# A change to a kernel

A Trainium2 kernel in Tile for eight cores. Each change is traced through the code before it is run; then its result is given, and at the end why.

## The inputs

From the reference program:

~~~python
kernel_name = 'mk_conv_preact_d1_conv_nhwc1024_a5e183'
_drawn_inputs = setup_float32
def setup_float32(seed: int = 0):
    np.random.seed(seed)
    _w = jnp.asarray
    def _rec_inputs():
        import jax
        import jax.numpy as jnp
        _gk = jax.random.key(0)
        x = -0.0002928 + 1 * jax.random.normal(jax.random.fold_in(_gk, 1), (2, 16, 128, 1024), jnp.float32)
        return x
    x = _rec_inputs()
    def _L0_conv_setup():
        import jax, jax.numpy as jnp
        import numpy as np
        EMBED_DIM = 1024
        NUM_HEADS = 16
        LB_HEADS = 8
        LA_HEADS = 8
        HEAD_DIM = EMBED_DIM // NUM_HEADS
        def _masked_attention(xf, Wq, Wk, Wv, lookahead):
            q = jnp.einsum('bnd,hed->bhne', xf, Wq)
            k = jnp.einsum('bnd,hed->bhne', xf, Wk)
            v = jnp.einsum('bnd,hed->bhne', xf, Wv)
            scale = 1.0 / jnp.sqrt(jnp.asarray(q.shape[-1], q.dtype))
            s = jnp.einsum('bhqe,bhke->bhqk', q, k) * scale
            n = s.shape[-1]
            i = jnp.arange(n)
            mask = i[:, None] <= i[None, :] if lookahead else i[:, None] >= i[None, :]
            s = jnp.where(mask, s, jnp.finfo(s.dtype).min)
            p = jax.nn.softmax(s, axis=-1)
            return jnp.einsum('bhqk,bhke->bhqe', p, v)
        key = jax.random.key(0)
        ks = jax.random.split(key, 8)
        B, T, F, D = (2, 16, 128, EMBED_DIM)
        def xavier(k, shape):
            fan_out, fan_in = (shape[-2], shape[-1])
            lim = float(np.sqrt(6.0 / (fan_in + fan_out)))
            return jax.random.uniform(k, shape, jnp.float32, -lim, lim)
        return {'x': jax.random.normal(ks[0], (B, T, F, D), jnp.float32), 'Wq_lb': xavier(ks[1], (LB_HEADS, HEAD_DIM, D)), 'Wk_lb': xavier(ks[2], (LB_HEADS, HEAD_DIM, D)), 'Wv_lb': xavier(ks[3], (LB_HEADS, HEAD_DIM, D)), 'Wq_la': xavier(ks[4], (LA_HEADS, HEAD_DIM, D)), 'Wk_la': xavier(ks[5], (LA_HEADS, HEAD_DIM, D)), 'Wv_la': xavier(ks[6], (LA_HEADS, HEAD_DIM, D)), 'Wo': xavier(ks[7], (D, D))}
    _L0_conv_all = _L0_conv_setup()
    _L0_conv_in = {k: v for k, v in _L0_conv_all.items() if k in ('Wq_lb', 'Wk_lb', 'Wv_lb', 'Wq_la', 'Wk_la', 'Wv_la', 'Wo', )}
    del _L0_conv_all
    return {
        "x": x,
        "L0_conv_Wq_lb": _L0_conv_in["Wq_lb"],
        "L0_conv_Wk_lb": _L0_conv_in["Wk_lb"],
        "L0_conv_Wv_lb": _L0_conv_in["Wv_lb"],
        "L0_conv_Wq_la": _L0_conv_in["Wq_la"],
        "L0_conv_Wk_la": _L0_conv_in["Wk_la"],
        "L0_conv_Wv_la": _L0_conv_in["Wv_la"],
        "L0_conv_Wo": _L0_conv_in["Wo"],
    }
def setup_float32(seed=0):
    import zlib
    import numpy as np
    out = dict(_drawn_inputs(seed))
    spreads = {}
    factors = {}
    for name, (base, spread) in spreads.items():
        noise = np.random.default_rng([zlib.crc32(name.encode()), seed]).standard_normal(out[name].shape)
        drawn = base * np.exp(spread * noise) if base else spread * noise
        out[name] = jnp.asarray(drawn.astype(out[name].dtype))
    for name, factor in factors.items():
        out[name] = (out[name] * factor).astype(out[name].dtype)
    return out
def setup_inputs():
    return {k: jnp.asarray(v).astype(jnp.bfloat16) for k, v in setup_float32(0).items()}
~~~

## The kernel

This version passes the check below.

~~~python
from concourse import bass, mybir
from concourse.masks import make_identity
BF = mybir.dt.bfloat16
F32 = mybir.dt.float32
ACT = mybir.ActivationFunctionType
OP = mybir.AluOpType
GROUPS = [list(range(8))]
def input_shard_spec():
    spec = {"x": ("core_a", None, None, None)}
    for w in ("Wq", "Wk", "Wv"):
        for side in ("lb", "la"):
            spec[f"L0_conv_{w}_{side}"] = (("core_b", "hbm"), None, None)
    return spec
def kernel(tc, ins, outs):
    nc = tc.nc
    x = ins["x"]
    out = outs[0]
    xf = x[0].rearrange("t p d -> (t p) d")
    with (
        tc.sbuf_pool(name="const", bufs=1) as const,
        tc.sbuf_pool(name="big", bufs=1) as big,
        tc.sbuf_pool(name="work", bufs=1) as work,
        tc.psum_pool(name="ps", bufs=1) as ps,
    ):
        ident = const.tile([128, 128], BF, name="ident")
        make_identity(nc, ident[:])
        gavg = const.tile([128, 128], F32, name="gavg")
        nc.vector.memset(gavg[:], 0.0)
        for g in range(4):
            nc.vector.memset(gavg[32 * g : 32 * g + 32, 32 * g : 32 * g + 32], 1.0 / 32.0)
        mhalf = const.tile([128, 1], F32, name="mhalf")
        nc.vector.memset(mhalf[:], -0.5)
        wT = {}
        for w, side in (("Wk", "lb"), ("Wq", "lb")):
            wT[w, side] = big.tile([128, 8, 128], BF, name=f"{w}{side}")
            nc.sync.dma_start_transpose(
                out=wT[w, side][:], in_=ins[f"L0_conv_{w}_{side}"].rearrange("h e d -> (h e) d")
            )
        xT = [big.tile([128, 2048], BF, name=f"xT{c}") for c in range(8)]
        for c in range(8):
            nc.sync.dma_start_transpose(out=xT[c][:], in_=xf[:, 128 * c : 128 * c + 128])
        wvT = big.tile([128, 8, 256], BF, name="wvT")
        for s, side in enumerate(("lb", "la")):
            nc.sync.dma_start_transpose(
                out=wvT[:, :, 128 * s : 128 * s + 128],
                in_=ins[f"L0_conv_Wv_{side}"].rearrange("h e d -> (h e) d"),
            )
        for w, side in (("Wk", "la"), ("Wq", "la")):
            wT[w, side] = big.tile([128, 8, 128], BF, name=f"{w}{side}")
            nc.sync.dma_start_transpose(
                out=wT[w, side][:], in_=ins[f"L0_conv_{w}_{side}"].rearrange("h e d -> (h e) d")
            )
        woT = big.tile([128, 8, 1024], BF, name="woT")
        nc.sync.dma_start_transpose(out=woT[:], in_=ins["L0_conv_Wo"][:, :])
        xres = big.tile([128, 2, 2, 1024], BF, name="xres")
        pid = nc.sync.partition_id()
        for t in range(2):
            for hh in range(2):
                src = x[0, bass.ds((pid % 4) * 2 + (8 * t + hh), 1), :, :]
                nc.sync.dma_start(
                    out=xres[64 * hh : 64 * hh + 64, t, :, :],
                    in_=src.rearrange("o (g j) f -> j (o g) f", g=2),
                )
        kT = [big.tile([128, 2048], BF, name=f"kT{t}") for t in range(2)]
        qT = [big.tile([128, 2048], BF, name=f"qT{t}") for t in range(2)]
        sA = [ps.tile([128, 2, 512], F32, name="s", bufs=2) for _ in range(2)]
        oA = [ps.tile([128, 512], F32, name="o", bufs=2) for _ in range(2)]
        gA = ps.tile([128, 512], F32, name="g", bufs=2)
        accs = [sA[0][:, 0, :], sA[0][:, 1, :], sA[1][:, 0, :], sA[1][:, 1, :], oA[0][:], oA[1][:], gA[:]]
        jobs = [("Wk", 0), ("Wq", 0), ("Wk", 1), ("Wq", 1), ("Wk", 2), ("Wq", 2), ("Wk", 3)]
        stat_ps = ps.tile([128, 8, 2], F32, name="g", bufs=2)
        junk = work.tile([128, 1024], BF, name="junk")
        for c in range(8):
            st = work.tile([128, 2, 6], F32, name="st", bufs=3)
            mv = work.tile([128, 2], F32, name="mv", bufs=3)
            sm = work.tile([128, 2], F32, name="sm", bufs=3)
            for i in range(2):
                nc.vector.bn_stats(out=st[:, i, :], in_=xT[c][:, 512 * i : 512 * i + 512])
            nc.scalar.activation(junk[:], xT[c][:, 1024:2048], ACT.Square, accum_out=sm[:, 1:2])
            nc.scalar.activation(junk[:], xT[c][:, 1024:2048], ACT.Identity, accum_out=sm[:, 0:1])
            nc.vector.bn_aggr(out=mv[:], in_=st[:])
            cmb = work.tile([128, 2], F32, name="cmb", bufs=3)
            nc.vector.scalar_tensor_tensor(
                out=mv[:, 1:2], in0=mv[:, 0:1], scalar=mv[:, 0:1], in1=mv[:, 1:2], op0=OP.mult, op1=OP.add
            )
            nc.vector.tensor_scalar(out=mv[:], in0=mv[:], scalar1=0.5, scalar2=None, op0=OP.mult)
            nc.vector.scalar_tensor_tensor(
                out=cmb[:], in0=sm[:], scalar=1.0 / 2048.0, in1=mv[:], op0=OP.mult, op1=OP.add
            )
            nc.tensor.matmul(stat_ps[:, c, :], gavg[:], cmb[:], start=True, stop=True)
            gs = work.tile([128, 4], F32, name="gs", bufs=3)
            nc.vector.tensor_copy(gs[:, 0:2], stat_ps[:, c, :])
            nc.vector.tensor_scalar(
                out=gs[:, 2:3], in0=gs[:, 0:1], scalar1=gs[:, 0:1], scalar2=None, op0=OP.mult
            )
            nc.vector.scalar_tensor_tensor(
                out=gs[:, 1:2], in0=gs[:, 1:2], scalar=1e-5, in1=gs[:, 2:3], op0=OP.add, op1=OP.subtract
            )
            nc.gpsimd.tensor_tensor(out=gs[:, 2:3], in0=gs[:, 1:2], in1=mhalf[:], op=OP.pow)
            nc.vector.scalar_tensor_tensor(
                out=gs[:, 3:4], in0=gs[:, 0:1], scalar=-1.0, in1=gs[:, 2:3], op0=OP.mult, op1=OP.mult
            )
            nc.vector.tensor_scalar(
                out=xT[c][:, 0:1024], in0=xT[c][:, 0:1024], scalar1=gs[:, 2:3], scalar2=gs[:, 3:4],
                op0=OP.mult, op1=OP.add,
            )
            nc.gpsimd.tensor_scalar(
                out=xT[c][:, 1024:2048], in0=xT[c][:, 1024:2048], scalar1=gs[:, 2:3], scalar2=gs[:, 3:4],
                op0=OP.mult, op1=OP.add,
            )
            for (w, n), acc in zip(jobs, accs):
                nc.tensor.matmul(
                    acc, wT[w, "lb"][:, c, :], xT[c][:, 512 * n : 512 * n + 512], start=c == 0, stop=c == 7
                )
        for i, ((w, n), acc) in enumerate(zip(jobs, accs)):
            dst = (kT if w == "Wk" else qT)[0][:, 512 * n : 512 * n + 512]
            if i % 2 == 0:
                nc.scalar.copy(dst, acc)
            else:
                nc.vector.tensor_copy(dst, acc)
        def project(w, t, n):
            acc = ps.tile([128, 512], F32, name="g", bufs=2)
            for c in range(8):
                nc.tensor.matmul(
                    acc[:], wT[w, ("lb", "la")[t]][:, c, :], xT[c][:, 512 * n : 512 * n + 512],
                    start=c == 0, stop=c == 7,
                )
            nc.vector.tensor_copy((kT if w == "Wk" else qT)[t][:, 512 * n : 512 * n + 512], acc[:])
        vv = [big.tile([128, 4, 65], BF, name=f"v{i}") for i in range(16)]
        for i in range(16):
            nc.gpsimd.memset(vv[i][:, :, 64:65], 1.0)
        def project_v(i):
            acc = ps.tile([128, 512], F32, name="g", bufs=2)
            for c in range(8):
                nc.tensor.matmul(
                    acc[:, 0:256], xT[c][:, 128 * i : 128 * i + 128], wvT[:, c, :], start=c == 0, stop=c == 7
                )
            nc.vector.tensor_copy(vv[i][:, :, 0:64], acc[:, 0:256].rearrange("p (h e) -> p h e", h=4))
        rec = big.tile([128, 16, 4], F32, name="rec")
        oT = [[big.tile([128, 8, 2, 64], BF, name=f"oT{t}{g}") for g in range(2)] for t in range(2)]
        def attend(t, qc):
            o = [ps.tile([128, 512], F32, name="o", bufs=2) for _ in range(2)]
            kts = list(range(0, 4 * qc + 4)) if t == 0 else list(range(4 * qc, 16))
            first = [True, True]
            plan = []
            for kt in kts:
                i = kt - 4 * qc
                if 0 <= i < 4:
                    lo, hi = (128 * i, 512) if t == 0 else (0, 128 * i + 128)
                else:
                    lo, hi = 0, 512
                plan.append((kt, i, lo, hi))
            for kt, i, lo, hi in plan:
                s = ps.tile([128, 2, 512], F32, name="s", bufs=2)
                for h in range(2):
                    nc.tensor.matmul(
                        s[:, h, lo:hi],
                        kT[t][64 * h : 64 * h + 64, 128 * kt : 128 * kt + 128],
                        qT[t][64 * h : 64 * h + 64, 512 * qc + lo : 512 * qc + hi],
                        start=True, stop=True,
                    )
                p = work.tile([128, 2, 512], BF, name="p", bufs=6)
                nc.scalar.activation(p[:, :, lo:hi], s[:, :, lo:hi], ACT.Exp, scale=0.125)
                if 0 <= i < 4:
                    d = 128 * i
                    sgn = 1 if t == 0 else -1
                    nc.gpsimd.affine_select(
                        out=p[:, :, d : d + 128], in_=p[:, :, d : d + 128], pattern=[[0, 2], [sgn, 128]],
                        compare_op=OP.is_ge, fill=0.0, base=0, channel_multiplier=-sgn,
                    )
                    z = None
                    if t == 0 and i % 2 == 1:
                        z = d - 128
                    if t == 1 and i % 2 == 0:
                        z = d + 128
                    if z is not None:
                        nc.gpsimd.memset(p[:, :, z : z + 128], 0.0)
                for h in range(2):
                    for m in range(2):
                        if 256 * m >= hi or 256 * m + 256 <= lo:
                            continue
                        for par in range(2):
                            gidx = 2 * m + par
                            nc.tensor.matmul(
                                o[h][:, 65 * gidx : 65 * gidx + 65],
                                p[:, h, 256 * m + par : 256 * m + 256 : 2],
                                vv[kt][:, 2 * t + h, :],
                                start=first[h], stop=kt == kts[-1], skip_group_check=True,
                            )
                            first[h] = False
            for h in range(2):
                ov = o[h][:, 0:260].rearrange("p (g e) -> p g e", g=4)
                r = rec[:, (t * 4 + qc) * 2 + h, :]
                nc.vector.reciprocal(r, ov[:, :, 64])
                on = work.tile([128, 4, 64], BF, name="on", bufs=4)
                nc.vector.tensor_tensor(
                    out=on[:], in0=ov[:, :, 0:64], in1=r.unsqueeze(2).broadcast_to([128, 4, 64]), op=OP.mult
                )
                tp = ps.tile([128, 2, 128], BF, name="g", bufs=2)
                for m in range(2):
                    nc.tensor.transpose(
                        tp[:, m, :], on[:, 2 * m : 2 * m + 2, :].rearrange("p g e -> p (g e)"), ident[:]
                    )
                j0 = 32 * (qc % 2)
                nc.vector.tensor_copy(
                    oT[t][qc // 2][:, :, h, j0 : j0 + 32].rearrange("p k j -> p j k"),
                    tp[:].rearrange("p m (j k) -> p (m j) k", k=8),
                )
        send = [[big.tile([128, 1024], BF, name=f"send{t}{g}") for g in range(2)] for t in range(2)]
        def output(t, g):
            for n in range(2):
                acc = ps.tile([128, 512], F32, name="g", bufs=2)
                for k in range(8):
                    nc.tensor.matmul(
                        acc[:], oT[t][g][:, k, :, :].rearrange("p h j -> p (h j)"),
                        woT[:, k, 512 * n : 512 * n + 512], start=k == 0, stop=k == 7,
                    )
                nc.vector.tensor_tensor(
                    out=send[t][g][:, 512 * n : 512 * n + 512], in0=acc[:],
                    in1=xres[:, t, g, 512 * n : 512 * n + 512], op=OP.add,
                )
        recv = [[big.tile([128, 8, 1024], BF, name=f"recv{t}{g}") for g in range(2)] for t in range(2)]
        def gather(cc, sem, t, g):
            n = cc.remote_dma_broadcast_einops(
                recv[t][g][:], send[t][g][:], remote_sem=sem, repeat="R p f -> S p R f"
            )
            cc.wait_inc(sem, n, acquire=[recv[t][g][:]])
            for b in range(2):
                for hh in range(2):
                    o4 = out[b, 8 * t : 8 * t + 8, 64 * g : 64 * g + 64, :].rearrange("(c h) j f -> h j c f", h=2)
                    nc.sync.dma_start(
                        out=o4[hh], in_=recv[t][g][64 * hh : 64 * hh + 64, 4 * b : 4 * b + 4, :]
                    )
        with tc.collective(
            replica_groups=GROUPS, shared_outs=[recv[t][g][:] for t in range(2) for g in range(2)], sems=4
        ) as cc:
            for qc in range(4):
                for i in range(4 * qc, 4 * qc + 4):
                    project_v(i)
                if qc == 3:
                    project("Wq", 0, 3)
                attend(0, qc)
                if qc % 2 == 1:
                    output(0, qc // 2)
                    gather(cc, cc.sems[qc // 2], 0, qc // 2)
                if qc == 0:
                    pass
            for n in range(4):
                project("Wk", 1, n)
            for n in range(4):
                project("Wq", 1, n)
            for qc in range(4):
                attend(1, qc)
                if qc % 2 == 1:
                    output(1, qc // 2)
                    gather(cc, cc.sems[2 + qc // 2], 1, qc // 2)
~~~

## The check

Each version is built for the chip and then run in the instruction-level simulator with its race detector on. The run must end, and the outputs must be finite and agree with the reference within bounds. A version can fail by a data race, a semaphore race, a deadlock, NaN or inf, wrong values, a read of memory that it has not written, or a refusal by the build. The simulator fills memory that was never written with NaN and refuses most reads of bytes that still belong to an earlier tile. Tile gives a tile its slot at its first write; tiles of one tag take their slots in the order in which the code first writes them, while other ready work may be reordered; a deadlock over slots is found when the kernel is built.

## Change 1, to the kernel above

~~~diff
--- before.py
+++ after.py
@@ -1,16 +1,45 @@
+from collections import deque
 from concourse import bass, mybir
 from concourse.masks import make_identity
 BF = mybir.dt.bfloat16
 F32 = mybir.dt.float32
 ACT = mybir.ActivationFunctionType
 OP = mybir.AluOpType
+ENG = mybir.EngineType
 GROUPS = [list(range(8))]
+SIDES = ("lb", "la")
+NS = 896
 def input_shard_spec():
     spec = {"x": ("core_a", None, None, None)}
     for w in ("Wq", "Wk", "Wv"):
-        for side in ("lb", "la"):
+        for side in SIDES:
             spec[f"L0_conv_{w}_{side}"] = (("core_b", "hbm"), None, None)
     return spec
+class Filler:
+    def __init__(self):
+        self.items = deque()
+        self.cost = 0.0
+    def add(self, name, gen, cost, front=False):
+        item = [name, gen, cost]
+        (self.items.appendleft if front else self.items.append)(item)
+        self.cost += cost
+    def _step(self):
+        item = self.items[0]
+        try:
+            c = next(item[1])
+            item[2] -= c
+            self.cost -= c
+            return c
+        except StopIteration:
+            self.cost -= item[2]
+            self.items.popleft()
+            return 0.0
+    def pull(self, budget):
+        while budget > 0 and self.items:
+            budget -= self._step()
+    def require(self, name):
+        while any(i[0] == name for i in self.items):
+            self._step()
 def kernel(tc, ins, outs):
     nc = tc.nc
     x = ins["x"]
@@ -22,145 +51,191 @@
         tc.sbuf_pool(name="work", bufs=1) as work,
         tc.psum_pool(name="ps", bufs=1) as ps,
     ):
-        ident = const.tile([128, 128], BF, name="ident")
-        make_identity(nc, ident[:])
-        gavg = const.tile([128, 128], F32, name="gavg")
-        nc.vector.memset(gavg[:], 0.0)
-        for g in range(4):
-            nc.vector.memset(gavg[32 * g : 32 * g + 32, 32 * g : 32 * g + 32], 1.0 / 32.0)
-        mhalf = const.tile([128, 1], F32, name="mhalf")
-        nc.vector.memset(mhalf[:], -0.5)
+        def w2(name):
+            return ins[f"L0_conv_{name}"].rearrange("h e d -> (h e) d")
         wT = {}
-        for w, side in (("Wk", "lb"), ("Wq", "lb")):
-            wT[w, side] = big.tile([128, 8, 128], BF, name=f"{w}{side}")
-            nc.sync.dma_start_transpose(
-                out=wT[w, side][:], in_=ins[f"L0_conv_{w}_{side}"].rearrange("h e d -> (h e) d")
-            )
+        def load_w(w, t):
+            wT[w, t] = big.tile([128, 8, 128], BF, name=f"{w}{t}")
+            nc.sync.dma_start_transpose(out=wT[w, t][:], in_=w2(f"{w}_{SIDES[t]}"))
         xT = [big.tile([128, 2048], BF, name=f"xT{c}") for c in range(8)]
-        for c in range(8):
+        def load_x(c):
             nc.sync.dma_start_transpose(out=xT[c][:], in_=xf[:, 128 * c : 128 * c + 128])
-        wvT = big.tile([128, 8, 256], BF, name="wvT")
-        for s, side in enumerate(("lb", "la")):
-            nc.sync.dma_start_transpose(
-                out=wvT[:, :, 128 * s : 128 * s + 128],
-                in_=ins[f"L0_conv_Wv_{side}"].rearrange("h e d -> (h e) d"),
-            )
-        for w, side in (("Wk", "la"), ("Wq", "la")):
-            wT[w, side] = big.tile([128, 8, 128], BF, name=f"{w}{side}")
-            nc.sync.dma_start_transpose(
-                out=wT[w, side][:], in_=ins[f"L0_conv_{w}_{side}"].rearrange("h e d -> (h e) d")
-            )
+        load_x(0)
+        load_x(1)
+        load_w("Wk", 0)
+        load_w("Wq", 0)
+        for c in range(2, 8):
+            load_x(c)
+        for w, t in (("Wv", 0), ("Wk", 1), ("Wq", 1), ("Wv", 1)):
+            load_w(w, t)
         woT = big.tile([128, 8, 1024], BF, name="woT")
         nc.sync.dma_start_transpose(out=woT[:], in_=ins["L0_conv_Wo"][:, :])
-        xres = big.tile([128, 2, 2, 1024], BF, name="xres")
+        xres = big.tile([128, 2, 4, 512], BF, name="xres")
         pid = nc.sync.partition_id()
         for t in range(2):
             for hh in range(2):
                 src = x[0, bass.ds((pid % 4) * 2 + (8 * t + hh), 1), :, :]
-                nc.sync.dma_start(
-                    out=xres[64 * hh : 64 * hh + 64, t, :, :],
-                    in_=src.rearrange("o (g j) f -> j (o g) f", g=2),
-                )
+                for n in range(2):
+                    p0 = 64 * n + 32 * hh
+                    nc.sync.dma_start(
+                        out=xres[p0 : p0 + 32, t, :, :],
+                        in_=src[:, :, 512 * n : 512 * n + 512].rearrange("o (g j) f -> j (o g) f", g=4),
+                    )
+        ident = const.tile([128, 128], BF, name="ident")
+        make_identity(nc, ident[:])
+        gA_ = const.tile([128, 128], F32, name="gA_")
+        gB_ = const.tile([128, 128], F32, name="gB_")
+        for m, v in ((gA_, NS / 2048.0 / 32.0), (gB_, 1.0 / (2048.0 * 32.0))):
+            nc.vector.memset(m[:], 0.0)
+            for g in range(4):
+                nc.vector.memset(m[32 * g : 32 * g + 32, 32 * g : 32 * g + 32], v)
+        epsv = const.tile([128, 2], F32, name="epsv")
+        nc.vector.memset(epsv[:], 0.0)
+        nc.vector.memset(epsv[:, 1:2], 1e-5)
+        mhalf = const.tile([128, 1], F32, name="mhalf")
+        nc.vector.memset(mhalf[:], -0.5)
+        vv = [[big.tile([128, 2, 65], BF, name=f"v{t}_{i}") for i in range(16)] for t in range(2)]
+        for t in range(2):
+            for i in range(16):
+                nc.gpsimd.memset(vv[t][i][:, :, 64:65], 1.0)
         kT = [big.tile([128, 2048], BF, name=f"kT{t}") for t in range(2)]
         qT = [big.tile([128, 2048], BF, name=f"qT{t}") for t in range(2)]
         sA = [ps.tile([128, 2, 512], F32, name="s", bufs=2) for _ in range(2)]
         oA = [ps.tile([128, 512], F32, name="o", bufs=2) for _ in range(2)]
         gA = ps.tile([128, 512], F32, name="g", bufs=2)
+        stat = ps.tile([128, 8, 2], F32, name="g", bufs=2)
         accs = [sA[0][:, 0, :], sA[0][:, 1, :], sA[1][:, 0, :], sA[1][:, 1, :], oA[0][:], oA[1][:], gA[:]]
         jobs = [("Wk", 0), ("Wq", 0), ("Wk", 1), ("Wq", 1), ("Wk", 2), ("Wq", 2), ("Wk", 3)]
-        stat_ps = ps.tile([128, 8, 2], F32, name="g", bufs=2)
-        junk = work.tile([128, 1024], BF, name="junk")
-        for c in range(8):
-            st = work.tile([128, 2, 6], F32, name="st", bufs=3)
-            mv = work.tile([128, 2], F32, name="mv", bufs=3)
-            sm = work.tile([128, 2], F32, name="sm", bufs=3)
-            for i in range(2):
-                nc.vector.bn_stats(out=st[:, i, :], in_=xT[c][:, 512 * i : 512 * i + 512])
-            nc.scalar.activation(junk[:], xT[c][:, 1024:2048], ACT.Square, accum_out=sm[:, 1:2])
-            nc.scalar.activation(junk[:], xT[c][:, 1024:2048], ACT.Identity, accum_out=sm[:, 0:1])
-            nc.vector.bn_aggr(out=mv[:], in_=st[:])
-            cmb = work.tile([128, 2], F32, name="cmb", bufs=3)
-            nc.vector.scalar_tensor_tensor(
-                out=mv[:, 1:2], in0=mv[:, 0:1], scalar=mv[:, 0:1], in1=mv[:, 1:2], op0=OP.mult, op1=OP.add
+        junk = work.tile([128, 2048 - NS], BF, name="junk")
+        gs = [work.tile([128, 3], F32, name=f"gs{c}") for c in range(8)]
+        def normalise(c):
+            nc.vector.tensor_scalar(
+                out=xT[c][:], in0=xT[c][:], scalar1=gs[c][:, 0:1], scalar2=gs[c][:, 2:3],
+                op0=OP.subtract, op1=OP.mult,
             )
-            nc.vector.tensor_scalar(out=mv[:], in0=mv[:], scalar1=0.5, scalar2=None, op0=OP.mult)
-            nc.vector.scalar_tensor_tensor(
-                out=cmb[:], in0=sm[:], scalar=1.0 / 2048.0, in1=mv[:], op0=OP.mult, op1=OP.add
-            )
-            nc.tensor.matmul(stat_ps[:, c, :], gavg[:], cmb[:], start=True, stop=True)
-            gs = work.tile([128, 4], F32, name="gs", bufs=3)
-            nc.vector.tensor_copy(gs[:, 0:2], stat_ps[:, c, :])
-            nc.vector.tensor_scalar(
-                out=gs[:, 2:3], in0=gs[:, 0:1], scalar1=gs[:, 0:1], scalar2=None, op0=OP.mult
-            )
-            nc.vector.scalar_tensor_tensor(
-                out=gs[:, 1:2], in0=gs[:, 1:2], scalar=1e-5, in1=gs[:, 2:3], op0=OP.add, op1=OP.subtract
-            )
-            nc.gpsimd.tensor_tensor(out=gs[:, 2:3], in0=gs[:, 1:2], in1=mhalf[:], op=OP.pow)
-            nc.vector.scalar_tensor_tensor(
-                out=gs[:, 3:4], in0=gs[:, 0:1], scalar=-1.0, in1=gs[:, 2:3], op0=OP.mult, op1=OP.mult
-            )
-            nc.vector.tensor_scalar(
-                out=xT[c][:, 0:1024], in0=xT[c][:, 0:1024], scalar1=gs[:, 2:3], scalar2=gs[:, 3:4],
-                op0=OP.mult, op1=OP.add,
-            )
-            nc.gpsimd.tensor_scalar(
-                out=xT[c][:, 1024:2048], in0=xT[c][:, 1024:2048], scalar1=gs[:, 2:3], scalar2=gs[:, 3:4],
-                op0=OP.mult, op1=OP.add,
-            )
+        def kq(c):
             for (w, n), acc in zip(jobs, accs):
                 nc.tensor.matmul(
-                    acc, wT[w, "lb"][:, c, :], xT[c][:, 512 * n : 512 * n + 512], start=c == 0, stop=c == 7
-                )
-        for i, ((w, n), acc) in enumerate(zip(jobs, accs)):
-            dst = (kT if w == "Wk" else qT)[0][:, 512 * n : 512 * n + 512]
-            if i % 2 == 0:
-                nc.scalar.copy(dst, acc)
-            else:
-                nc.vector.tensor_copy(dst, acc)
+                    acc, wT[w, 0][:, c, :], xT[c][:, 512 * n : 512 * n + 512], start=c == 0, stop=c == 7
+                )
+        with tc.manual_schedule(engines={ENG.PE, ENG.DVE, ENG.Activation}):
+            for c in range(8):
+                st = work.tile([128, 2, 6], F32, name="st", bufs=3)
+                mv = work.tile([128, 2], F32, name="mv", bufs=3)
+                sm = work.tile([128, 2], F32, name="sm", bufs=3)
+                nc.scalar.activation(junk[:], xT[c][:, NS:], ACT.Square, accum_out=sm[:, 1:2])
+                nc.scalar.activation(junk[:], xT[c][:, NS:], ACT.Identity, accum_out=sm[:, 0:1])
+                for i in range(2):
+                    nc.vector.bn_stats(out=st[:, i, :], in_=xT[c][:, NS // 2 * i : NS // 2 * (i + 1)])
+                nc.vector.bn_aggr(out=mv[:], in_=st[:])
+                nc.vector.scalar_tensor_tensor(
+                    out=mv[:, 1:2], in0=mv[:, 0:1], scalar=mv[:, 0:1], in1=mv[:, 1:2], op0=OP.mult, op1=OP.add
+                )
+                nc.tensor.matmul(stat[:, c, :], gA_[:], mv[:], start=True, stop=False)
+                nc.tensor.matmul(stat[:, c, :], gB_[:], sm[:], start=False, stop=True)
+                if c:
+                    normalise(c - 1)
+                    kq(c - 1)
+                nc.vector.tensor_tensor(out=gs[c][:, 0:2], in0=stat[:, c, :], in1=epsv[:], op=OP.add)
+                nc.vector.scalar_tensor_tensor(
+                    out=gs[c][:, 1:2], in0=gs[c][:, 0:1], scalar=gs[c][:, 0:1], in1=gs[c][:, 1:2],
+                    op0=OP.mult, op1=OP.subtract, reverse1=True,
+                )
+                nc.gpsimd.tensor_tensor(out=gs[c][:, 2:3], in0=gs[c][:, 1:2], in1=mhalf[:], op=OP.pow)
+            normalise(7)
+            kq(7)
+            for i, ((w, n), acc) in enumerate(zip(jobs, accs)):
+                dst = (kT if w == "Wk" else qT)[0][:, 512 * n : 512 * n + 512]
+                if i % 2 == 0:
+                    nc.scalar.copy(dst, acc)
+                else:
+                    nc.vector.tensor_copy(dst, acc)
+        MM = 0.265
         def project(w, t, n):
             acc = ps.tile([128, 512], F32, name="g", bufs=2)
             for c in range(8):
                 nc.tensor.matmul(
-                    acc[:], wT[w, ("lb", "la")[t]][:, c, :], xT[c][:, 512 * n : 512 * n + 512],
-                    start=c == 0, stop=c == 7,
-                )
-            nc.vector.tensor_copy((kT if w == "Wk" else qT)[t][:, 512 * n : 512 * n + 512], acc[:])
-        vv = [big.tile([128, 4, 65], BF, name=f"v{i}") for i in range(16)]
-        for i in range(16):
-            nc.gpsimd.memset(vv[i][:, :, 64:65], 1.0)
-        def project_v(i):
+                    acc[:], wT[w, t][:, c, :], xT[c][:, 512 * n : 512 * n + 512], start=c == 0, stop=c == 7
+                )
+                if c == 7:
+                    nc.vector.tensor_copy((kT if w == "Wk" else qT)[t][:, 512 * n : 512 * n + 512], acc[:])
+                yield MM
+        def project_v(t, n):
+            for i in range(4 * n, 4 * n + 4):
+                acc = ps.tile([128, 512], F32, name="g", bufs=2)
+                for c in range(8):
+                    nc.tensor.matmul(
+                        acc[:, 0:128], xT[c][:, 128 * i : 128 * i + 128], wT["Wv", t][:, c, :],
+                        start=c == 0, stop=c == 7,
+                    )
+                    if c == 7:
+                        nc.vector.tensor_copy(
+                            vv[t][i][:, :, 0:64], acc[:, 0:128].rearrange("p (h e) -> p h e", h=2)
+                        )
+                    yield MM / 4
+        oT = {}
+        recv = {}
+        send = {}
+        def output(cc, sem, t, qc):
             acc = ps.tile([128, 512], F32, name="g", bufs=2)
-            for c in range(8):
-                nc.tensor.matmul(
-                    acc[:, 0:256], xT[c][:, 128 * i : 128 * i + 128], wvT[:, c, :], start=c == 0, stop=c == 7
-                )
-            nc.vector.tensor_copy(vv[i][:, :, 0:64], acc[:, 0:256].rearrange("p (h e) -> p h e", h=4))
-        rec = big.tile([128, 16, 4], F32, name="rec")
-        oT = [[big.tile([128, 8, 2, 64], BF, name=f"oT{t}{g}") for g in range(2)] for t in range(2)]
-        def attend(t, qc):
-            o = [ps.tile([128, 512], F32, name="o", bufs=2) for _ in range(2)]
-            kts = list(range(0, 4 * qc + 4)) if t == 0 else list(range(4 * qc, 16))
-            first = [True, True]
-            plan = []
-            for kt in kts:
-                i = kt - 4 * qc
-                if 0 <= i < 4:
-                    lo, hi = (128 * i, 512) if t == 0 else (0, 128 * i + 128)
-                else:
-                    lo, hi = 0, 512
-                plan.append((kt, i, lo, hi))
-            for kt, i, lo, hi in plan:
-                s = ps.tile([128, 2, 512], F32, name="s", bufs=2)
+            for k in range(8):
+                for n in range(2):
+                    nc.tensor.matmul(
+                        acc[64 * n : 64 * n + 64, :], oT[t, qc][:, k, :, :].rearrange("p h j -> p (h j)"),
+                        woT[:, k, 512 * n : 512 * n + 512], start=k == 0, stop=k == 7, skip_group_check=True,
+                    )
+                if k == 7:
+                    nc.vector.tensor_tensor(
+                        out=send[t, qc][:], in0=acc[:], in1=xres[:, t, qc, :], op=OP.add,
+                    )
+                    gather(cc, sem, t, qc)
+                yield MM
+        def gather(cc, sem, t, qc):
+            r = recv[t, qc]
+            n = cc.remote_dma_broadcast_einops(r[:], send[t, qc][:], remote_sem=sem, repeat="R p f -> S p R f")
+            cc.wait_inc(sem, n, acquire=[r[:]])
+            for b in range(2):
+                o5 = out[b, 8 * t : 8 * t + 8, 32 * qc : 32 * qc + 32, :].rearrange(
+                    "(c h) j (n f) -> n h j c f", h=2, n=2
+                )
+                for n in range(2):
+                    for hh in range(2):
+                        p0 = 64 * n + 32 * hh
+                        nc.sync.dma_start(out=o5[n, hh], in_=r[p0 : p0 + 32, 4 * b : 4 * b + 4, :])
+        rec = big.tile([128, 8, 2, 4], F32, name="rec")
+        def tiles_of(t, qc):
+            rng = {}
+            for i in range(4):
+                rng[i] = (128 * i, 512) if t == 0 else (0, 128 * i + 128)
+            order = (0, 1, 3, 2) if t == 0 else (3, 2, 0, 1)
+            a, b, c, d = order
+            full = range(0, 4 * qc) if t == 0 else range(4 * qc + 4, 16)
+            tiles = [[(kt, 0, 512, 0)] for kt in full]
+            tiles.append([(4 * qc + a, *rng[a], 0)])
+            wb = rng[b][1] - rng[b][0]
+            tiles.append([(4 * qc + b, *rng[b], 0), (4 * qc + c, *rng[c], wb)])
+            tiles.append([(4 * qc + d, *rng[d], 0)])
+            return tiles
+        def scores(t, qc, tile_):
+            s = ps.tile([128, 2, 512], F32, name="s", bufs=2)
+            width = 0
+            for kt, lo, hi, col in tile_:
                 for h in range(2):
                     nc.tensor.matmul(
-                        s[:, h, lo:hi],
+                        s[:, h, col : col + hi - lo],
                         kT[t][64 * h : 64 * h + 64, 128 * kt : 128 * kt + 128],
                         qT[t][64 * h : 64 * h + 64, 512 * qc + lo : 512 * qc + hi],
                         start=True, stop=True,
                     )
-                p = work.tile([128, 2, 512], BF, name="p", bufs=6)
-                nc.scalar.activation(p[:, :, lo:hi], s[:, :, lo:hi], ACT.Exp, scale=0.125)
+                width = col + hi - lo
+            return s, width
+        def softmax_part(t, qc, tile_, s, width):
+            res = []
+            segs = []
+            for kt, lo, hi, col in tile_:
+                p = work.tile([128, 2, 512], BF, name="p", bufs=8)
+                nc.scalar.activation(p[:, :, lo:hi], s[:, :, col : col + hi - lo], ACT.Exp, scale=0.125)
+                i = kt - 4 * qc
                 if 0 <= i < 4:
                     d = 128 * i
                     sgn = 1 if t == 0 else -1
@@ -168,89 +243,114 @@
                         out=p[:, :, d : d + 128], in_=p[:, :, d : d + 128], pattern=[[0, 2], [sgn, 128]],
                         compare_op=OP.is_ge, fill=0.0, base=0, channel_multiplier=-sgn,
                     )
-                    z = None
-                    if t == 0 and i % 2 == 1:
-                        z = d - 128
-                    if t == 1 and i % 2 == 0:
-                        z = d + 128
+                    z = d - 128 if (t == 0 and i % 2 == 1) else d + 128 if (t == 1 and i % 2 == 0) else None
                     if z is not None:
                         nc.gpsimd.memset(p[:, :, z : z + 128], 0.0)
+                res.append((kt, lo, hi, p))
+            return res
+        def weighted(t, qc, parts, o, state):
+            for kt, lo, hi, p in parts:
+                state["left"] -= 1
                 for h in range(2):
                     for m in range(2):
                         if 256 * m >= hi or 256 * m + 256 <= lo:
                             continue
                         for par in range(2):
-                            gidx = 2 * m + par
+                            g = 2 * m + par
                             nc.tensor.matmul(
-                                o[h][:, 65 * gidx : 65 * gidx + 65],
-                                p[:, h, 256 * m + par : 256 * m + 256 : 2],
-                                vv[kt][:, 2 * t + h, :],
-                                start=first[h], stop=kt == kts[-1], skip_group_check=True,
+                                o[h][:, 65 * g : 65 * g + 65], p[:, h, 256 * m + par : 256 * m + 256 : 2],
+                                vv[t][kt][:, h, :], start=state["first"][h], stop=state["left"] == 0,
+                                skip_group_check=True,
                             )
-                            first[h] = False
+                            state["first"][h] = False
+        def finish(t, qc, o):
+            ons = []
             for h in range(2):
                 ov = o[h][:, 0:260].rearrange("p (g e) -> p g e", g=4)
-                r = rec[:, (t * 4 + qc) * 2 + h, :]
+                r = rec[:, t * 4 + qc, h, :]
                 nc.vector.reciprocal(r, ov[:, :, 64])
                 on = work.tile([128, 4, 64], BF, name="on", bufs=4)
                 nc.vector.tensor_tensor(
                     out=on[:], in0=ov[:, :, 0:64], in1=r.unsqueeze(2).broadcast_to([128, 4, 64]), op=OP.mult
                 )
-                tp = ps.tile([128, 2, 128], BF, name="g", bufs=2)
-                for m in range(2):
-                    nc.tensor.transpose(
-                        tp[:, m, :], on[:, 2 * m : 2 * m + 2, :].rearrange("p g e -> p (g e)"), ident[:]
-                    )
-                j0 = 32 * (qc % 2)
-                nc.vector.tensor_copy(
-                    oT[t][qc // 2][:, :, h, j0 : j0 + 32].rearrange("p k j -> p j k"),
-                    tp[:].rearrange("p m (j k) -> p (m j) k", k=8),
-                )
-        send = [[big.tile([128, 1024], BF, name=f"send{t}{g}") for g in range(2)] for t in range(2)]
-        def output(t, g):
-            for n in range(2):
-                acc = ps.tile([128, 512], F32, name="g", bufs=2)
-                for k in range(8):
-                    nc.tensor.matmul(
-                        acc[:], oT[t][g][:, k, :, :].rearrange("p h j -> p (h j)"),
-                        woT[:, k, 512 * n : 512 * n + 512], start=k == 0, stop=k == 7,
-                    )
-                nc.vector.tensor_tensor(
-                    out=send[t][g][:, 512 * n : 512 * n + 512], in0=acc[:],
-                    in1=xres[:, t, g, 512 * n : 512 * n + 512], op=OP.add,
-                )
-        recv = [[big.tile([128, 8, 1024], BF, name=f"recv{t}{g}") for g in range(2)] for t in range(2)]
-        def gather(cc, sem, t, g):
-            n = cc.remote_dma_broadcast_einops(
-                recv[t][g][:], send[t][g][:], remote_sem=sem, repeat="R p f -> S p R f"
-            )
-            cc.wait_inc(sem, n, acquire=[recv[t][g][:]])
-            for b in range(2):
-                for hh in range(2):
-                    o4 = out[b, 8 * t : 8 * t + 8, 64 * g : 64 * g + 64, :].rearrange("(c h) j f -> h j c f", h=2)
-                    nc.sync.dma_start(
-                        out=o4[hh], in_=recv[t][g][64 * hh : 64 * hh + 64, 4 * b : 4 * b + 4, :]
-                    )
-        with tc.collective(
-            replica_groups=GROUPS, shared_outs=[recv[t][g][:] for t in range(2) for g in range(2)], sems=4
-        ) as cc:
-            for qc in range(4):
-                for i in range(4 * qc, 4 * qc + 4):
-                    project_v(i)
-                if qc == 3:
-                    project("Wq", 0, 3)
-                attend(0, qc)
-                if qc % 2 == 1:
-                    output(0, qc // 2)
-                    gather(cc, cc.sems[qc // 2], 0, qc // 2)
-                if qc == 0:
-                    pass
+                ons.append(on)
+            def flip():
+                tp = ps.tile([128, 2, 2, 128], BF, name="g", bufs=2)
+                for h in range(2):
+                    for m in range(2):
+                        nc.tensor.transpose(
+                            tp[:, h, m, :], ons[h][:, 2 * m : 2 * m + 2, :].rearrange("p g e -> p (g e)"), ident[:]
+                        )
+                oT[t, qc] = work.tile([128, 8, 2, 32], BF, name="oT", bufs=8)
+                for h in range(2):
+                    nc.vector.tensor_copy(
+                        oT[t, qc][:, :, h, :].rearrange("p k j -> p j k"),
+                        tp[:, h].rearrange("p m (j k) -> p (m j) k", k=8),
+                    )
+            return flip
+        chunks = [(0, 0), (0, 1), (0, 2), (0, 3), (1, 3), (1, 2), (1, 1), (1, 0)]
+        for t, qc in chunks:
+            send[t, qc] = big.tile([128, 512], BF, name=f"send{t}{qc}")
+            recv[t, qc] = big.tile([128, 8, 512], BF, name=f"recv{t}{qc}")
+        with (
+            tc.collective(replica_groups=GROUPS, shared_outs=[r[:] for r in recv.values()], sems=8) as cc,
+            tc.manual_schedule(engines={ENG.PE}),
+        ):
+            fill = Filler()
             for n in range(4):
-                project("Wk", 1, n)
-            for n in range(4):
-                project("Wq", 1, n)
-            for qc in range(4):
-                attend(1, qc)
-                if qc % 2 == 1:
-                    output(1, qc // 2)
-                    gather(cc, cc.sems[2 + qc // 2], 1, qc // 2)
+                fill.add(f"V0{n}", project_v(0, n), 8 * MM)
+                if n == 1:
+                    fill.add("Wq03", project("Wq", 0, 3), 8 * MM)
+            for n in (3, 2, 1, 0):
+                fill.add(f"Wk1{n}", project("Wk", 1, n), 8 * MM)
+                fill.add(f"Wq1{n}", project("Wq", 1, n), 8 * MM)
+                fill.add(f"V1{n}", project_v(1, n), 8 * MM)
+            batches = []
+            for ci, (t, qc) in enumerate(chunks):
+                tl = tiles_of(t, qc)
+                if t == 1:
+                    tl = tl[-3:] + tl[:-3]
+                for b0 in range(0, len(tl), 2):
+                    batches.append((ci, t, qc, tl[b0 : b0 + 2], b0 + 2 >= len(tl)))
+            future_wo = 8 * 8 * MM
+            pend = None
+            flips = []
+            oacc = {}
+            def drain_batch(pb):
+                nonlocal future_wo
+                ci, t, qc, parts, last = pb
+                fill.require(f"V{t}{qc}")
+                if ci not in oacc:
+                    oacc[ci] = (
+                        [ps.tile([128, 512], F32, name="o", bufs=2) for _ in range(2)],
+                        {"first": [True, True], "left": (4 * qc + 4) if t == 0 else (16 - 4 * qc)},
+                    )
+                o, state = oacc[ci]
+                for pr in parts:
+                    weighted(t, qc, pr, o, state)
+                if last:
+                    flips.append((t, qc, finish(t, qc, o), ci))
+            for bi, (ci, t, qc, tl, last) in enumerate(batches):
+                if t == 0 and qc == 3:
+                    fill.require("Wq03")
+                if t == 1:
+                    fill.require(f"Wk1{qc}")
+                    fill.require(f"Wq1{qc}")
+                ss = [scores(t, qc, tl_) for tl_ in tl]
+                parts = [softmax_part(t, qc, tl_, *s) for tl_, s in zip(tl, ss)]
+                ready, flips[:] = flips[:], []
+                for ft, fq, flip, fci in ready:
+                    flip()
+                    fill.add(f"O{ft}{fq}", output(cc, cc.sems[fci], ft, fq), 8 * MM, front=bi > len(batches) - 4)
+                    future_wo -= 8 * MM
+                if pend is not None:
+                    drain_batch(pend)
+                left = len(batches) - bi
+                fill.pull((fill.cost + future_wo - 8 * MM) / left)
+                pend = (ci, t, qc, parts, last)
+            drain_batch(pend)
+            fill.pull(1e9)
+            for ft, fq, flip, fci in flips:
+                flip()
+                fill.add(f"O{ft}{fq}", output(cc, cc.sems[fci], ft, fq), 8 * MM)
+            fill.pull(1e9)
~~~

### Trace

1. The diff, in order.
   - `Filler`, `SIDES`, `NS = 896`: a deque of generators; no memory.
   - Loads: `Wv` becomes two `[128, 8, 128]` tiles, the transposes are reordered, `xres` becomes `[128, 2, 4, 512]`.
   - Constants: `gA_`, `gB_`, `epsv`; `vv` becomes 2×16 tiles `[128, 2, 65]`.
   - Statistics: split at column 896, two accumulating matmuls into `stat` (tag g), manual order on PE, DVE and ACT; `normalise` on DVE alone.
   - `project`, `project_v`, `output`: generators holding tag g.
   - `tiles_of`, `scores`, `softmax_part`, `weighted`, `finish`/`flip`: packed score tiles, `p` with 8 slots, `oT` with 8.
   - `send`/`recv`: eight each, `[128, 512]` and `[128, 8, 512]`, with 8 semaphores.
   - Batch loop under `tc.manual_schedule(engines={ENG.PE})`.

2. Statistics. `bn_stats` covers columns 0:448 and 448:896, equal counts, so `bn_aggr` gives mean and variance over 896. The next line makes column 1 mean²+var. `gA_` holds 896/2048/32 and multiplies `mv`; `gB_` holds 1/(2048·32) and multiplies the sums over 1152 columns. Their sum over 32 partitions is the group mean and E[x²]. `epsv` adds 0 and 1e-5. With `reverse1=True` taken as swapping the second operation's operands, column 1 becomes E[x²]+eps−mean². The power −0.5 is taken of a positive number. `normalise` computes (x−mean)·rstd. The values agree with the old formula.

3. Do the `stat` groups disturb one another? Column pair c opens with `start=True, stop=False` and closes with the next matmul. The Trainium skill's PSUM page states that a first matmul clears bits over the whole bank, not data; pair c−1 is already complete, so its data stays. `kq` goes to other banks. Closed.

4. Manual order at the start, c=0, 1, 7. At c=0, PE needs `mv` and `sm`, both issued earlier. At c=1, DVE has `normalise(0)` after `mv`; it needs `gs[0][:, 2:3]` from Pool, issued at c=0. `kq(0)` then needs that result. `gs[1]` needs `stat` pair 1, earlier on PE. After the loop come `normalise(7)` and `kq(7)`. Every dependency points backwards in the text, and `st`, `mv`, `sm` with 3 slots free through earlier readers. PSUM is s 2×2 banks, o 2, g 2: eight banks; `stat` and `gA` take the two g slots. No cycle.

5. Can three g tiles be open at once? One generator at the deque's front may hold `acc` between pulls, and `flip` takes `tp` (1024 bytes, one bank): two slots. A third would need `front=True` to put an output ahead of a half-run item. Batches per chunk are 2, 4, 6, 8, 2, 4, 6, 8, total 40. `front` is true for bi 37 to 39. Chunk 6's last batch is bi 31, drained at bi 32, flipped at bi 33, with `front` false. Chunk 7's last is bi 39, flipped after the loop. The front branch never acts. In `project_v`, `acc` of the next i comes after the copy of the previous one has been issued; that DVE copy needs only earlier PE work. No slot deadlock.

6. Are the projections emitted before their reads? The first drain, at bi 1, calls `require("V00")`, which steps from the front until that item leaves. `Wq03` is required before the scores of (0,3). For t=1, `Wk13`, `Wq13`, `V13` lead and FIFO order serves qc 2, 1, 0; chunk (1,2) reads key tiles 8 to 15, covered by blocks 2 and 3. `kT[0]` is filled by the seven startup jobs. All producers come first.

7. Packed scores. For t=0, i=1 is (128, 512) at column 0, width 384; i=3 is (384, 512) at column 384, width 128. Sum 512, one bank per head. The second `start=True` clears bits over a bank whose first group is finished; data survives. The exp reads `col : col + hi - lo`, exactly the written columns. For t=1, i=2 has width 384 and i=0 has width 128. Good.

8. Does `weighted` read unwritten `p`? For t=0: i=1 reads 0:256 with z=0 filled; i=3 reads 256:512 with z=256; i=0 and i=2 begin on 256-boundaries. For t=1: i=2 fills 384:512, i=0 fills 128:256, i=1 ends at 256, i=3 is full. No unwritten bytes. `left` starts at 4qc+4 or 16−4qc and equals the number of parts. The first `start` per head clears the bank and each other region overwrites on its first touch; the four 65-column regions are disjoint. For t=1, qc=3, the last part is i=1 and skips m=1, so that region sees no `stop`; the Trainium skill gives `last_mm` no observable effect, and `skip_group_check=True` covers the group check.

9. Slots of `p`, `s`, `o`, `on`. A batch has at most three parts, so two batches need 6 of 8 `p` slots; the older batch is consumed by PE before the next scores. Each batch writes two `s` tiles, freed by exps whose `p` slots come from earlier PE work. `o` of a new chunk is taken after `finish` of the old one is issued. `on` has 4, two per chunk, read by a flip one batch later. Closed.

10. `output`. Does interleaving n=0 and n=1 in one bank lose sums? n=0 writes partitions 0:64, n=1 writes 64:128. The zero region is bank × written quadrants, so the starts do not meet. lhsT is `[128, 64]` contiguous and the output starts at 64, a column tile. The add reads one PSUM input, which is legal. Rows are 64n+32h+j, matching `xres` with p0 = 64n+32hh and block qc of 32 rows.

11. `gather`. `recv` is `[128, 8, 512]`; `o5[n, hh]` is `[32, 4, 512]` in j, c, f, equal to `r[p0 : p0 + 32, 4b : 4b + 4, :]`. Each chunk has its own `cc.sems[fci]`, 0 to 7, so no wait meets another chunk's increments. Each send precedes its wait and all cores run the same order. The last output is flipped and pulled inside the context.

12. Space. `recv` 64 KiB, `send` 8 KiB, `xT` 32 KiB, weights 28 KiB, `kT`/`qT` 16 KiB, `p` 16 KiB, `xres` 8 KiB, `oT` 8 KiB, `vv` about 9 KiB, the rest about 7 KiB: near 196 KiB against 208 usable. It fits.

13. Weighing. No step found a fault. The riskiest new access is `tp` in tag g beside a half-run `acc`; the line `front=bi > len(batches) - 4`, never true when a flip is ready, keeps it at two slots. What remains is the unprinted meaning of `reverse1` and of `manual_schedule`. The forecast is a pass.

Verdict before the run: it passes the check (chance of passing: 83 in 100).

### Result

The version passed the check.

## Why change 1 passed

A near version deadlocked:

~~~text
concourse.bass_interp.DeadlockException: Deadlock detected!
Tile oT_1378 (needed by I-1379, InstTensorCopy from kernel.py::286) is waiting for a slot of tag 'oT' (without tag= or offset=, a tile's tag is its name) of pool 'work' (bufs=3); all of that tag's slots are held by oT_1062, oT_625, oT_815.
Tile g_1474 (needed by I-1475, InstMatmult from kernel.py::281) is waiting for a slot of tag 'g' (without tag= or offset=, a tile's tag is its name) of pool 'ps' (bufs=2); all of that tag's slots are held by g_1373, g_1458.
If the tiles on a line above must be live at the same time, raise bufs= for their tag or give some of them another tag.
[cut]
~~~

From that version to this one:

~~~diff
--- before.py
+++ after.py
@@ -282,5 +282,5 @@
                             tp[:, h, m, :], ons[h][:, 2 * m : 2 * m + 2, :].rearrange("p g e -> p (g e)"), ident[:]
                         )
-                oT[t, qc] = work.tile([128, 8, 2, 32], BF, name="oT", bufs=3)
+                oT[t, qc] = work.tile([128, 8, 2, 32], BF, name="oT", bufs=8)
                 for h in range(2):
                     nc.vector.tensor_copy(
~~~

The place most easily broken is the lifetime of the `oT` tiles. `flip` writes one per chunk, and it stays held until the matmuls of that chunk's `output` have read it. Those matmuls go through `fill.add(f"O{ft}{fq}", ...)` to the tail of a FIFO deque, behind all 17 projection items, which were queued first, because `front=bi > len(batches) - 4` is never true when a flip is ready. PE keeps the written order under `tc.manual_schedule(engines={ENG.PE})`, so outputs cannot be pulled forward. `bufs=8` gives each of the eight chunks its own slot, so no copy into `oT` waits for an earlier output.

The near version differs only in `bufs=3`. Its message says `oT_1378` waits while `oT_1062, oT_625, oT_815` hold all three slots: a fourth chunk was flipped before any output had released a tile. That copy must read its `tp`, so the `g` slot stays held (likely `g_1373`). The next transpose's `g_1474` finds `g_1458`, likely a half-run projection, in the other slot. PE stops there, ahead of the outputs that would free `oT`. The deciding rule, a slot freed only after its last reader, comes from the code and the message; the build found the cycle, so no program existed.

On a chip. No chip run of this version is shown, and a pass in the simulator leaves that open.

The trace in hindsight. The forecast was right, but no step tested the `oT` slots. Step 5 came nearest: its FIFO count holds (40 batches, `front` never acting), yet it called "No slot deadlock" from tag g alone. Step 12 met `oT` only as 8 KiB of space, and step 13 ranked tag g as riskiest, where the message shows `oT` exhausted too.

Step 9's "Each batch writes two `s` tiles" is false: chunks have 3, 7, 11 or 15 tiles, so the last batch of each, 8 of 40, writes one. Step 6's "`kT[0]` is filled by the seven startup jobs" is false: four fill it, three fill `qT[0]`. Neither alters the result.

Steps 2 and 13 left the meaning of `reverse1` open; the pass settles it for the simulator.

To carry over. When work that reads pool tiles is deferred into a FIFO queue on a manually ordered engine, count how many such tiles are live at once, each from its first write until its last deferred reader, and compare the largest count with `bufs` for that tag, as well as for the tag that feeds it.
